# A change to a kernel

A Trainium2 kernel in Tile for eight cores. Each change is traced through the code before it is run; then its result is given, and at the end why.

## The inputs

From the reference program:

~~~python
kernel_name = 'mk_seq_postln_d2_jaxref_r8_3eb74a'
~~~

The reference program's inputs, by name, type and shape, before any split over the cores:

~~~text
L0_attn_x: bfloat16 [2, 512, 256]
L0_attn_w_q: bfloat16 [256, 256]
L0_attn_b_q: bfloat16 [256]
L0_attn_w_k: bfloat16 [256, 256]
L0_attn_b_k: bfloat16 [256]
L0_attn_w_v: bfloat16 [256, 256]
L0_attn_b_v: bfloat16 [256]
L0_attn_w_g: bfloat16 [256, 256]
L0_attn_b_g: bfloat16 [256]
L0_attn_w_o: bfloat16 [256, 256]
L0_attn_b_o: bfloat16 [256]
L0_attn_gn_weight: bfloat16 [256]
L0_attn_gn_bias: bfloat16 [256]
L0_ffn_w1: bfloat16 [704, 256]
L0_ffn_w2: bfloat16 [704, 256]
L0_ffn_w3: bfloat16 [256, 704]
L1_attn_Wq: bfloat16 [16, 256, 16]
L1_attn_bq: bfloat16 [16, 16]
L1_attn_Wk: bfloat16 [16, 256, 16]
L1_attn_bk: bfloat16 [16, 16]
L1_attn_Wv: bfloat16 [16, 256, 16]
L1_attn_bv: bfloat16 [16, 16]
L1_attn_Wo: bfloat16 [256, 256]
L1_attn_bo: bfloat16 [256]
L1_ffn_W_router: bfloat16 [8, 256]
L1_ffn_W_sgate: bfloat16 [1, 256]
L1_ffn_Ws_gate_up: bfloat16 [256, 1408]
L1_ffn_Ws_down: bfloat16 [704, 256]
L1_ffn_We_gate_up: bfloat16 [8, 256, 352]
L1_ffn_We_down: bfloat16 [8, 176, 256]
~~~

## The kernel

This version passes the check below.

~~~python
import numpy as np
from concourse import mybir
import concourse.bass as bass
from concourse.bass import RegisterHandles, RuntimeValue
BF = mybir.dt.bfloat16
F32 = mybir.dt.float32
HF = mybir.dt.float16
I32 = mybir.dt.int32
ALU = mybir.AluOpType
ACT = mybir.ActivationFunctionType
ET = mybir.EngineType
AX = mybir.AxisListType
GROUPS = [list(range(8))]
def input_shard_spec():
    eight = ("core_a", "core_b", "hbm")
    return {"L0_attn_x": ("core_a", None, None), "L0_ffn_w1": (eight, None), "L0_ffn_w2": (eight, None),
            "L0_ffn_w3": (eight, None)}
def _tables():
    hd, heads, n = 32, 8, 512
    t = np.linspace(0.0, 1.0, hd // 2).astype(np.float32)
    thetas = np.repeat((1.0 / np.float32(10000.0) ** t).astype(np.float32), 2)
    pos = (np.arange(n, dtype=np.float32)[:, None] * thetas[None, :]).astype(np.float64)
    sin, cos = np.sin(pos), np.cos(pos)
    sins = sin * np.where(np.arange(hd) % 2 == 0, -1.0, 1.0)
    gam = 1.0 - np.exp(np.linspace(np.log(1 / 32), np.log(1 / 64), heads))
    r = np.arange(128)
    gp = gam[:, None] ** r[None, :]
    gm = gam[:, None] ** (-r[None, :].astype(np.float64)) / np.sqrt(hd)
    qk = np.zeros((4, 128, 2, 2, 2, 128))
    kt = np.zeros((4, 128, 3, 2, 8, 32))
    cv = np.zeros((4, 128, 4))
    for i in range(4):
        for p in range(128):
            for g in range(2):
                h, d = g * 4 + p // 32, p % 32
                for cs, tab in enumerate((cos, sins)):
                    qk[i, p, cs, g, 0] = tab[128 * i + r, d] * gp[h]
                    qk[i, p, cs, g, 1] = tab[128 * i + r, d] * gm[h]
        for c in range(3):
            cv[i, :, c] = 1.0 if c < i else 0.0
            if c < i:
                dec = gam[None, :] ** (128 * i - (128 * c + r))[:, None] / np.sqrt(hd)
                for cs, tab in enumerate((cos, sins)):
                    kt[i, :, c, cs] = tab[128 * c:128 * c + 128][:, None, :] * dec[:, :, None]
        cv[i, :, 3] = 1e-5
    cb = np.zeros((128, 512))
    cb[:, 0:128] = np.eye(128)
    cb[:, 128:256] = (r[None, :] >= r[:, None])
    cb[:, 256:384] = (r[None, :] // 32 == r[:, None] // 32)
    cb[:, 384:512] = (r[None, :] == (r[:, None] ^ 1))
    return (qk.reshape(4 * 128, 1024).astype(np.float16), kt.reshape(4 * 128, 1536).astype(np.float16),
            cv.reshape(4 * 128, 4).astype(np.float32), cb.astype(np.float16))
def kernel(tc, ins, outs):
    with tc.manual_schedule():
        _kernel(tc, ins, outs)
def _kernel(tc, ins, outs):
    nc = tc.nc
    out = outs[0]
    V, S, G, T = nc.vector, nc.scalar, nc.gpsimd, nc.tensor
    qk_np, kt_np, cv_np, cb_np = _tables()
    qk_d = nc.inline_tensor(qk_np, name="qk_tab")
    kt_d = nc.inline_tensor(kt_np, name="kt_tab")
    cv_d = nc.inline_tensor(cv_np, name="cv_tab")
    cb_d = nc.inline_tensor(cb_np, name="cb_tab")
    with tc.sbuf_pool(name="sb", bufs=1) as P:
        psum = tc.psum_pool(name="ps", bufs=1)
        PS = psum.__enter__()
        def sb(name, shape, dt=HF):
            return P.tile(shape, dt, name=name, tag=name)
        def ps_tp(dt=HF):
            return PS.tile([128, 512 if dt == F32 else 1024], dt, name="tp", tag="tp", bufs=2)
        def ps_mm():
            return PS.tile([128, 2, 512], F32, name="mm", tag="mm", bufs=2)
        def ps_sm():
            return PS.tile([128, 512], F32, name="sm", tag="sm", bufs=2)
        SP = nc.sync
        def wload(eng, dst, name):
            eng.dma_start(out=dst, in_=ins[name].rearrange("(kc p) n -> p kc n", p=128))
        x = ins["L0_attn_x"]
        brow = sb("brow", [1, 8 * 256], BF)
        BQ, BK, BG, BO, LQ, LV, LO = range(7)
        xb = sb("xb", [128, 3, 256], BF)
        cb = sb("cb", [128, 512])
        wq = sb("wq", [128, 2, 256], BF)
        wk = sb("wk", [128, 2, 256], BF)
        wv = sb("wv", [128, 3, 256], BF)
        wg = sb("wg", [128, 2, 256], BF)
        xo = sb("xo", [128, 256], BF)
        qkt = sb("qkt", [128, 2, 512])
        ktab = sb("ktab", [128, 3, 2, 256])
        cv = sb("cv", [128, 4], F32)
        gnw = sb("gnw", [128, 256], BF)
        gnb = sb("gnb", [128, 256], BF)
        w12 = sb("w12", [88, 2, 256], BF)
        w3r = sb("w3r", [32, 704], BF)
        wo = sb("wo", [128, 2, 256], BF)
        l1w = {n: sb("l1" + n, [128, 16, 2, 16], BF) for n in ("Wq", "Wk", "Wv")}
        l1wo = sb("l1wo", [128, 2, 256], BF)
        wr = sb("wr", [9, 256], BF)
        weg = sb("weg", [128, 2, 8, 352], BF)
        wsg = sb("wsg", [128, 2, 1408], BF)
        wdn = sb("wdn", [128, 17, 256], BF)
        dum = sb("dum", [128, 1], F32)
        V.memset(dum[:], 0.0)
        zz = sb("zz", [128, 512], BF)
        V.memset(zz[:], 0.0)
        V.memset(wv[:, 2, :], 0.0)
        S.activation(dum[:], dum[:], ACT.Silu)
        SP.dma_start(out=xb[:], in_=x[0, 0:384, :].rearrange("(c p) f -> p c f", p=128))
        S.dma_start(out=cb[:], in_=cb_d[:, :])
        wload(SP, wk[:], "L0_attn_w_k")
        wload(S, wq[:], "L0_attn_w_q")
        wload(SP, wv[:, 0:2, :], "L0_attn_w_v")
        S.dma_start(out=wv[0:1, 2, :], in_=ins["L0_attn_b_v"][:].unsqueeze(0))
        SP.dma_start(out=brow[:, BK * 256:(BK + 1) * 256], in_=ins["L0_attn_b_k"][:].unsqueeze(0))
        SP.dma_start(out=brow[:, BQ * 256:(BQ + 1) * 256], in_=ins["L0_attn_b_q"][:].unsqueeze(0))
        S.dma_start(out=w12[:, 0, :], in_=ins["L0_ffn_w1"][:, :])
        SP.dma_start(out=w12[:, 1, :], in_=ins["L0_ffn_w2"][:, :])
        S.dma_start(out=w3r[:], in_=ins["L0_ffn_w3"][:, :])
        pid = G.partition_id()
        blk = pid % 4
        G.dma_start(out=xo[:], in_=x[0, bass.ds(blk * 128, 128), :])
        G.dma_start(out=cv[:], in_=cv_d[bass.ds(blk * 128, 128), :])
        G.dma_start(out=qkt[:].rearrange("p a b -> p (a b)"), in_=qk_d[bass.ds(blk * 128, 128), :])
        G.dma_start(out=ktab[:].rearrange("p a b c -> p (a b c)"), in_=kt_d[bass.ds(blk * 128, 128), :])
        wload(SP, wg[:], "L0_attn_w_g")
        SP.dma_start(out=brow[:, BG * 256:(BG + 1) * 256], in_=ins["L0_attn_b_g"][:].unsqueeze(0))
        SP.dma_start(out=gnw[:], in_=ins["L0_attn_gn_weight"][:].unsqueeze(0).broadcast_to((128, 256)))
        SP.dma_start(out=gnb[:], in_=ins["L0_attn_gn_bias"][:].unsqueeze(0).broadcast_to((128, 256)))
        wload(SP, wo[:], "L0_attn_w_o")
        SP.dma_start(out=brow[:, BO * 256:(BO + 1) * 256], in_=ins["L0_attn_b_o"][:].unsqueeze(0))
        ident = cb[:, 0:128]
        tri = cb[:, 128:256]
        bmask = cb[:, 256:384]
        swp = cb[:, 384:512]
        ones = sb("ones", [1, 128], BF)
        V.memset(ones[:], 1.0)
        onesm = sb("onesm", [128, 128], F32)
        V.memset(onesm[:], 1.0)
        eps = sb("eps", [128, 1], F32)
        V.memset(eps[:], 1e-5)
        ab = sb("ab", [128, 4], F32)
        V.memset(ab[:], 0.0)
        snd = sb("snd", [128, 608], BF)
        V.memset(snd[:], 0.0)
        va = sb("va", [128, 4, 16, 17])
        V.memset(va[:, :, :, 16:17], 1.0)
        Wq = sb("Wqz", [128, 2, 2, 256], BF)
        V.memset(Wq[:], 0.0)
        bqz = sb("bqz", [1, 2, 256], BF)
        V.memset(bqz[:], 0.0)
        vpid = V.partition_id()
        def warm(n):
            t = ps_tp(F32)
            for _ in range(n):
                T.matmul(t[:], zz[:, 0:128], zz[:], start=True, stop=True)
        def act_set(fn):
            S.activation(dum[:], eps[:], fn)
        def layernorm(psrc, dst, nm, mid=None):
            st = sb("st" + nm, [128, 6], F32)
            mv = sb("mv" + nm, [128, 2], F32)
            rs = sb("rs" + nm, [128, 1], F32)
            V.bn_stats(st[:], psrc)
            V.bn_aggr(mv[:], st[:])
            S.activation(rs[:], mv[:, 1:2], ACT.Abs_reciprocal_sqrt, bias=eps[:])
            if mid is not None:
                mid()
            pass
            V.tensor_scalar(dst, psrc, mv[:, 0:1], rs[:], ALU.subtract, ALU.mult)
        def hview(ap, d=32):
            return ap.rearrange("p (h d) -> p h d", d=d)
        xT = sb("xT", [128, 2, 512], BF)
        xoT = xT[:, :, 384:512]
        warm(6)
        identb = sb("identb", [128, 128], BF)
        V.tensor_copy(identb[:], ident)
        identb = identb[:]
        nidentb = sb("nidentb", [128, 128], BF)
        V.tensor_scalar(nidentb[:], ident, -1.0, None, ALU.mult)
        nidentb = nidentb[:]
        tp = ps_tp(BF)
        for k in range(2):
            for c in range(3):
                T.transpose(tp[:, k * 512 + c * 128:k * 512 + (c + 1) * 128], xb[:, c, k * 128:(k + 1) * 128], identb)
        V.tensor_copy(xT[:, 0, 0:384], tp[:, 0:384])
        V.tensor_copy(xT[:, 1, 0:384], tp[:, 512:896])
        tp2 = ps_tp(BF)
        for k in range(2):
            T.transpose(tp2[:, k * 128:(k + 1) * 128], xo[:, k * 128:(k + 1) * 128], identb)
        V.tensor_copy(xoT, tp2[:, 0:256].rearrange("p (k r) -> p k r", k=2))
        def brw(i, n=1):
            return brow[:, i * 256:(i + 1) * 256].unsqueeze(1).broadcast_to((1, n, 256))
        kmm = ps_mm()
        kps = kmm[:].rearrange("p a b -> p (a b)")
        for c in range(3):
            for k in range(2):
                T.matmul(kps[:, c * 256:(c + 1) * 256], xT[:, k, c * 128:(c + 1) * 128], wk[:, k, :], start=(c != 1 and k == 0), stop=False, skip_group_check=True)
        qkps = ps_sm()
        for g in range(2):
            for t, (wt, bi) in enumerate(((wq, BQ), (wk, BK))):
                o = qkps[:, g * 256 + t * 128:g * 256 + (t + 1) * 128]
                for k in range(2):
                    T.matmul(o, wt[:, k, g * 128:(g + 1) * 128], xoT[:, k, :], start=(g == 0 and t == 0 and k == 0), stop=False, skip_group_check=True)
        for t, bi in ((1, BK), (0, BQ)):
            for g in range(2):
                o = qkps[:, g * 256 + t * 128:g * 256 + (t + 1) * 128]
                T.matmul(o, brow[:, bi * 256 + g * 128:bi * 256 + (g + 1) * 128], ones[:], start=False, stop=True, skip_group_check=True)
        T.matmul(kmm[:, 0, :], ones[:], brw(BK, 2), start=False, stop=True, skip_group_check=True)
        T.matmul(kmm[:, 1, 0:256], ones[:], brw(BK), start=False, stop=True, skip_group_check=True)
        qk16 = sb("qk16", [128, 512])
        S.copy(qk16[:], qkps[:])
        qks = ps_sm()
        T.matmul(qks[:], swp, qk16[:], start=True, stop=True)
        kraw = sb("kraw", [128, 768])
        S.copy(kraw[:], kps[:, 0:768])
        scr = sb("scr", [128, 704], BF)
        for j in range(2):
            S.activation(scr[0:88, 0:256], w12[:, j, :], ACT.Abs, accum_out=ab[0:88, j:j + 1])
        S.activation(scr[0:32, :], w3r[:], ACT.Abs, accum_out=ab[0:32, 2:3])
        wvm = sb("wvm", [128, 24], F32)
        wvc = sb("wvc", [128, 3, 256])
        V.tensor_reduce(wvm[:], wv[:].rearrange("p k (h d) -> p (k h) d", d=32), axis=AX.X, op=ALU.add)
        V.tensor_scalar(wvm[:], wvm[:], 1.0 / 32, None, ALU.mult)
        G.tensor_tensor(wvc[:].rearrange("p k (h d) -> p (k h) d", d=32), wv[:].rearrange("p k (h d) -> p (k h) d", d=32),
                        wvm[:].unsqueeze(2).broadcast_to((128, 24, 32)), ALU.subtract)
        gtile = ps_tp(F32)
        gps = gtile[:, 0:256]
        for k in range(2):
            T.matmul(gps, xoT[:, k, :], wg[:, k, :], start=(k == 0), stop=False)
        T.matmul(gps, ones[:], brw(BG), start=False, stop=True)
        warm(3)
        vsm = (ps_sm(), ps_sm())
        for b in range(2):
            for c in (2 * b, 2 * b + 1):
                for k in range(2):
                    T.matmul(vsm[b][:, c % 2 * 256:(c % 2 + 1) * 256], xT[:, k, c * 128:(c + 1) * 128], wvc[:, k, :], start=(c % 2 == 0 and k == 0), stop=False, skip_group_check=True)
            T.matmul(vsm[b][:], ones[:], wvc[0:1, 2, :].unsqueeze(1).broadcast_to((1, 2, 256)), start=False, stop=True, skip_group_check=True)
        qkm = sb("qkm", [128, 2, 512])
        V.tensor_tensor(qkm[:, 0], qk16[:], qkt[:, 0], ALU.mult)
        V.tensor_tensor(qkm[:, 1], qks[:], qkt[:, 1], ALU.mult)
        qkT = sb("qkT", [128, 2, 2, 128])
        V.tensor_tensor(qkT[:].rearrange("p g t r -> p (g t r)"), qkm[:, 0], qkm[:, 1], ALU.add)
        sg = sb("sg", [128, 256])
        S.activation(sg[:], gps, ACT.Silu)
        vw = sb("vw", [128, 4, 256])
        S.copy(vw[:, 2:4, :].rearrange("p c f -> p (c f)"), vsm[1][:])
        vo = vw[:, 3, :]
        ktc = sb("ktc", [128, 3, 256])
        kts = sb("kts", [128, 3, 256])
        kt = (ktc, kts)
        V.tensor_tensor(ktc[:], kraw[:].rearrange("p (c f) -> p c f", c=3), ktab[:, :, 0, :], ALU.mult)
        ksw = kraw[:].rearrange("p (c m two) -> p c m two", c=3, two=2)
        tsw = ktab[:, :, 1, :].rearrange("p c (m two) -> p c m two", two=2)
        dsw = kts[:].rearrange("p c (m two) -> p c m two", two=2)
        for a in range(2):
            G.tensor_tensor(dsw[:, :, :, a], ksw[:, :, :, 1 - a], tsw[:, :, :, a], ALU.mult)
        abe = sb("abe", [128, 8, 4], F32)
        with tc.collective(replica_groups=GROUPS, shared_outs=[abe[:]], sems=1) as cc:
            (recv,) = cc.sems
            inc = cc.remote_dma_broadcast_einops(abe[:], ab[:], remote_sem=recv, repeat="R p f -> S p R f")
            cc.wait_inc(recv, inc, acquire=[abe[:]])
        V.tensor_copy(vw[:, 0:2, :].rearrange("p c f -> p (c f)"), vsm[0][:])
        G.memset(l1w["Wq"][0:1, 0, 0, 0:1], 0.0)
        for nme in ("Wq", "Wk", "Wv"):
            SP.dma_start(out=l1w[nme][:], in_=ins["L1_attn_" + nme].rearrange("h (p kc) d -> p h kc d", kc=2))
        for j, nme in ((LQ, "L1_attn_bq"), (LV, "L1_attn_bv")):
            SP.dma_start(out=brow[:, j * 256:(j + 1) * 256], in_=ins[nme][:, :].rearrange("h d -> (h d)").unsqueeze(0))
        SP.dma_start(out=brow[:, LO * 256:(LO + 1) * 256], in_=ins["L1_attn_bo"][:].unsqueeze(0))
        wload(SP, l1wo[:], "L1_attn_Wo")
        SP.dma_start(out=wr[0:8, :], in_=ins["L1_ffn_W_router"][:, :])
        SP.dma_start(out=wr[8:9, :], in_=ins["L1_ffn_W_sgate"][:, :])
        sgw = sb("sgw", [128, 256])
        sgb = sb("sgb", [128, 256])
        G.tensor_tensor(sgw[:], sg[:], gnw[:], ALU.mult)
        G.tensor_tensor(sgb[:], sg[:], gnb[:], ALU.mult)
        stp = [ps_mm(), ps_mm()]
        for h in range(4):
            rows = slice(32 * h, 32 * h + 32)
            for g in range(2):
                T.matmul(stp[h // 2][:, h % 2, g * 128:(g + 1) * 128], qkT[rows, g, 1, :], qkT[rows, g, 0, :], start=True, stop=True)
        gsum = ps_tp(F32)
        sps = ps_sm()
        for c in (0, 1, 2):
            if c == 2:
                T.matmul(gsum[:, 0:32], onesm[:], abe[:].rearrange("p r c -> p (r c)"), start=True, stop=True)
            for g in range(2):
                for t in range(2):
                    T.matmul(sps[:, g * 128:(g + 1) * 128], kt[t][:, c, g * 128:(g + 1) * 128], vw[:, c, g * 128:(g + 1) * 128],
                             start=(g == 0 and c == 0 and t == 0), stop=(c == 2 and t == 1), skip_group_check=True)
        warm(2)
        thr = sb("thr", [128, 2, 4], F32)
        pT = sb("pT", [128, 4, 2, 128])
        for hp in range(2):
            V.tensor_tensor(pT[:, 2 * hp:2 * hp + 2], stp[hp][:, :, 0:256].rearrange("p h (g r) -> p h g r", g=2), tri.unsqueeze(1).unsqueeze(1).broadcast_to((128, 2, 2, 128)), ALU.mult)
        act_set(ACT.Abs_reciprocal_sqrt)
        sbd = sb("sbd", [128, 2, 128])
        gs = sb("gs", [128, 4], F32)
        V.tensor_reduce(gs[:], gsum[:, 0:32].rearrange("p (r c) -> p c r", c=4), axis=AX.X, op=ALU.add)
        V.tensor_tensor(sbd[:], sps[:, 0:256].rearrange("p (g r) -> p g r", g=2), bmask.unsqueeze(1).broadcast_to((128, 2, 128)), ALU.mult)
        for s_, sgn in enumerate((1, -1)):
            V.tensor_scalar(thr[:, s_, :], gs[:], sgn * 0.5 / 180224, sgn * 0.5e-8, ALU.mult, ALU.add)
        q12 = sb("q12", [88, 2, 2, 256], BF)
        q3 = sb("q3", [32, 2, 704], BF)
        for j in range(2):
            for s_, op in enumerate((ALU.is_gt, ALU.is_lt)):
                V.tensor_scalar(q12[:, s_, j, :], w12[:, j, :], thr[0:88, s_, j:j + 1], None, op)
        ret = ps_mm()
        for g in range(2):
            T.matmul(ret[:, g, 0:128], qkT[:, g, 0, :], sbd[:, g, :], start=True, stop=False, skip_group_check=True)
            for h in range(4):
                T.matmul(ret[:, g, h * 32:(h + 1) * 32], pT[:, h, g, :], vo[:, g * 128 + h * 32:g * 128 + (h + 1) * 32],
                         start=False, stop=(h == 3), skip_group_check=True)
        aps = ps_sm()
        T.matmul(aps[:, 0:256], identb, xo[:], start=True, stop=False)
        T.matmul(aps[:, 0:256], ones[:], brw(BO), start=False, stop=False)
        qtp = ps_tp(F32)
        for j in range(2):
            for k in range(2):
                for s_, idm in enumerate((identb, nidentb)):
                    T.matmul(qtp[:, (j * 2 + k) * 88:(j * 2 + k + 1) * 88], q12[:, s_, j, k * 128:(k + 1) * 128], idm[0:88, 0:88], start=(s_ == 0), stop=(s_ == 1))
        warm(2)
        sq = sb("sq", [128, 2, 128], F32)
        ss = sb("ss", [128, 8], F32)
        u0 = sb("u0", [128, 256])
        rv = ret[:, :, 0:128]
        S.activation(sq[:], rv, ACT.Square)
        V.tensor_reduce(ss[:], sq[:].rearrange("p g (h d) -> p (g h) d", d=32), axis=AX.X, op=ALU.add)
        V.tensor_tensor(u0[:].rearrange("p (g c) -> p g c", g=2), rv, sgw[:].rearrange("p (g c) -> p g c", g=2), ALU.mult)
        S.activation(ss[:], ss[:], ACT.Abs_reciprocal_sqrt, bias=eps[:], scale=1.0 / 32)
        S.copy(snd[:, 0:352], qtp[:, 0:352])
        gate = sb("gate", [128, 256])
        V.tensor_tensor(hview(gate[:]), hview(u0[:]), ss[:].unsqueeze(2).broadcast_to((128, 8, 32)), ALU.mult)
        def transpose2(src, dst, perm=False):
            t2 = ps_tp()
            for k in range(2):
                T.transpose(t2[:, k * 128:(k + 1) * 128], src[:, k::2] if perm else src[:, k * 128:(k + 1) * 128], ident)
            V.tensor_copy(dst, t2[:, 0:256].rearrange("p (k r) -> p k r", k=2))
        gT = sb("gT", [128, 2, 128])
        for s_, op in enumerate((ALU.is_gt, ALU.is_lt)):
            V.tensor_scalar(q3[:, s_], w3r[:], thr[0:32, s_, 2:3], 0.5, op, ALU.mult)
        gtp = ps_tp(F32)
        for k in range(2):
            T.matmul(gtp[:, k * 128:(k + 1) * 128], sgb[:, k * 128:(k + 1) * 128], ident, start=(k == 0), stop=False, skip_group_check=True)
        for k in range(2):
            T.matmul(gtp[:, k * 128:(k + 1) * 128], gate[:, k * 128:(k + 1) * 128], ident, start=False, stop=True, skip_group_check=True)
        V.tensor_copy(gT[:], gtp[:, 0:256].rearrange("p (k r) -> p k r", k=2))
        qtq = ps_sm()
        for j in range(8):
            for s_, idm in enumerate((identb, nidentb)):
                T.matmul(qtq[0:88, j * 32:(j + 1) * 32], q3[:, s_, j * 88:(j + 1) * 88], idm[0:32, 0:32], start=(s_ == 0), stop=(s_ == 1))
        S.copy(snd[0:88, 352:608], qtq[0:88, 0:256])
        qall = sb("qall", [128, 8, 608], BF)
        with tc.collective(replica_groups=GROUPS, shared_outs=[qall[:]], sems=2) as cc:
            parts = [(0, 352), (352, 608)]
            incs = [cc.remote_dma_broadcast_einops(qall[:, :, a:b], snd[:, a:b], remote_sem=cc.sems[n], repeat="R p f -> S p R f") for n, (a, b) in enumerate(parts)]
            for n, (a, b) in enumerate(parts):
                cc.wait_inc(cc.sems[n], incs[n], acquire=[qall[:, :, a:b]])
        warm(1)
        for k in range(2):
            T.matmul(aps[:, 0:256], gT[:, k, :], wo[:, k, :], start=False, stop=(k == 1))
        bvt = ps_sm()
        for k in range(2):
            T.matmul(bvt[:, k:k + 1], brow[:, LV * 256 + k * 128:LV * 256 + (k + 1) * 128], ones[:, 0:1], start=True, stop=True)
        warm(4)
        x1 = sb("x1", [128, 256])
        layernorm(aps[:, 0:256], x1[:], "a")
        act_set(ACT.Exp)
        bvT = sb("bvT", [128, 2])
        def weg_load(kc):
            SP.dma_start(out=weg[:, kc], in_=ins["L1_ffn_We_gate_up"][:, kc * 128:(kc + 1) * 128, :].rearrange("e p i -> p e i"))
        V.memset(wsg[0:1, 0, 0:1], 0.0)
        SP.dma_start(out=wsg[:], in_=ins["L1_ffn_Ws_gate_up"].rearrange("(kc p) i -> p kc i", p=128))
        weg_load(0)
        x1T = sb("x1T", [128, 2, 128])
        transpose2(x1, x1T[:])
        V.tensor_copy(bvT[:], bvt[:, 0:2])
        for a in range(2):
            V.tensor_copy(bqz[:, a].rearrange("o (h d) -> o h d", h=16)[:, a::2], brow[:, LQ * 256:(LQ + 1) * 256].rearrange("o (h d) -> o h d", h=16)[:, a::2])
        th = sb("th", [88, 8, 128])
        hid = sb("hid", [88, 8, 128])
        for c in range(3):
            G.tensor_copy(va[:, c, :, 16], cv[:, c:c + 1].broadcast_to((128, 16)))
        fps = ps_sm()
        T.matmul(fps[:, 0:256], ident, x1[:], start=True, stop=False)
        for c0, n in ((0, 3), (3, 3), (6, 2)):
            if n == 3:
                h12 = ps_mm()[0:88]
            else:
                h12 = ps_tp(F32)[0:88].rearrange("p (w r) -> p w r", w=2)
            for w in range(2):
                for jj in range(n):
                    for k in range(2):
                        T.matmul(h12[:, w, jj * 128:(jj + 1) * 128], qall[:, c0 + jj, (w * 2 + k) * 88:(w * 2 + k + 1) * 88], x1T[:, k, :], start=(k == 0), stop=(k == 1))
            hc = slice(c0, c0 + n)
            S.activation(th[:, hc, :].rearrange("p a b -> p (a b)"), h12[:, 0, 0:n * 128], ACT.Tanh, scale=0.5)
            V.scalar_tensor_tensor(hid[:, hc, :].rearrange("p a b -> p (a b)"), th[:, hc, :].rearrange("p a b -> p (a b)"), 1.0, h12[:, 1, 0:n * 128], ALU.add, ALU.mult)
        q3g = qall[0:88, :, 352:608].rearrange("p r (j d) -> p j r d", d=32)
        for j in range(8):
            if j in (3, 6):
                warm(1)
            T.matmul(fps[:, 0:256], hid[:, j, :], q3g[:, j], start=False, stop=(j == 7))
        act_set(ACT.Abs_reciprocal_sqrt)
        wrt = ps_tp(BF)
        for k in range(2):
            T.transpose(wrt[:, k * 128:k * 128 + 9], wr[:, k * 128:(k + 1) * 128], identb[0:9, 0:9])
        brt = ps_sm()
        for k in range(2):
            T.matmul(brt[0:1, 256:512], bvT[:, k:k + 1], l1wo[:, k, :], start=(k == 0), stop=False)
        T.matmul(brt[0:1, 256:512], ones[:, 0:1], brow[:, LO * 256:(LO + 1) * 256], start=False, stop=True)
        wrT = sb("wrT", [128, 2, 9], BF)
        brow2 = sb("brow2", [1, 256])
        qpe = ps_mm()
        kvo = ps_mm()
        qps = (qpe[:, 0], kvo[:, 0])
        for a, q in enumerate(qps):
            for g in range(2):
                T.matmul(q[:, g * 128:(g + 1) * 128], bqz[:, a, g * 128:(g + 1) * 128], ones[:], start=(g == 0), stop=False, skip_group_check=True)
        warm(3)
        x2 = sb("x2", [128, 256])
        l1c = {}
        for a in range(2):
            G.tensor_copy(Wq[:, a].rearrange("p k (h d) -> p h k d", h=16)[:, a::2], l1w["Wq"][:, a::2])
        for nme in ("Wk", "Wv"):
            l1c[nme] = sb("l1c" + nme, [128, 2, 256], BF)
            G.tensor_copy(l1c[nme][:].rearrange("p k (h d) -> p h k d", h=16), l1w[nme][:])
        Wk, Wv = l1c["Wk"], l1c["Wv"]
        def small_copies():
            V.tensor_copy(wrT[:], wrt[:, 0:256].rearrange("p (k e) -> p k e", k=2)[:, :, 0:9])
            V.tensor_copy(brow2[:], brt[0:1, 256:512])
        layernorm(fps[:, 0:256], x2[:], "b", small_copies)
        act_set(ACT.Exp)
        x2T = sb("x2T", [128, 2, 128])
        transpose2(x2, x2T[:], perm=True)
        every = sb("every", [128, 8, 256])
        with tc.collective(replica_groups=GROUPS, shared_outs=[every[:]], sems=1) as cc:
            (recv,) = cc.sems
            inc = cc.remote_dma_broadcast_einops(every[:], x2T[:].rearrange("p k r -> p (k r)"), remote_sem=recv, repeat="R p f -> S p R f")
            cc.wait_inc(recv, inc, acquire=[every[:]])
        def qproj(a):
            for g in range(2):
                for k in range(2):
                    T.matmul(qps[a][:, g * 128:(g + 1) * 128], Wq[:, a, k, g * 128:(g + 1) * 128], x2T[:, k, :], start=False, stop=(g == 1 and k == 1), skip_group_check=True)
        qproj(0)
        kpo = ps_tp(F32)
        for g in range(2):
            for k in range(2):
                T.matmul(kpo[:, g * 128:(g + 1) * 128], Wk[:, k, g * 128:(g + 1) * 128], x2T[:, k, :], start=(k == 0), stop=(k == 1))
        qproj(1)
        qz = sb("qz", [128, 2, 2, 128])
        kTo = sb("kTo", [128, 2, 128])
        V.tensor_copy(qz[:, :, 0, :], qps[0][:, 0:256].rearrange("p (g r) -> p g r", g=2))
        S.copy(kTo[:], kpo[:, 0:256].rearrange("p (g r) -> p g r", g=2))
        S.copy(qz[:, :, 1, :], qps[1][:, 0:256].rearrange("p (g r) -> p g r", g=2))
        kTg = sb("kTg", [128, 2, 384])
        pr = sb("pr", [128, 4, 16, 128], BF)
        vops = ps_tp(F32)
        for k in range(2):
            T.matmul(vops[:, 0:256], x2T[:, k, :], Wv[:, k, :], start=(k == 0), stop=(k == 1))
        def scores(uu, jp, kTx):
            sp = ps_mm()
            for b in range(2):
                rows = slice(64 * jp + 32 * b, 64 * jp + 32 * b + 32)
                for g in range(2):
                    T.matmul(sp[:, b, g * 256:(g + 1) * 256], kTx[rows, g, :], qz[rows, g], start=True, stop=True)
            dst = pr[:, uu, jp * 8:(jp + 1) * 8, :]
            S.activation(dst.rearrange("p (b h) r -> p b (h r)", b=2), sp[:], ACT.Exp, scale=0.25)
        def hidx(h):
            return h % 8 // 2 * 4 + h // 8 * 2 + h % 2
        yps = ps_sm()
        T.matmul(yps[:, 0:272], zz[0:1, 0:128], zz[0:1, 128:400], start=True, stop=False, skip_group_check=True)
        def kgather(c):
            kg = ps_tp(F32)
            for g in range(2):
                for k in range(2):
                    T.matmul(kg[:, g * 128:(g + 1) * 128], Wk[:, k, g * 128:(g + 1) * 128], xg[:, c, k, :], start=(k == 0), stop=(k == 1))
            V.tensor_copy(kTg[:, :, c * 128:(c + 1) * 128], kg[:, 0:256].rearrange("p (g r) -> p g r", g=2))
        ops = ps_sm()
        def warm_ops(n):
            for _ in range(n):
                T.matmul(ops[:], zz[:, 0:128], zz[:], start=True, stop=True)
        def pv(uu, yps, jps=(0, 1)):
            for jp in jps:
                for h in [h for h in range(16) if h % 8 // 4 == jp]:
                    T.matmul(yps[:, h * 17:(h + 1) * 17], pr[:, uu, hidx(h), :], va[:, uu, h, :], start=False,
                             stop=(uu == 2 and jp == 1), skip_group_check=True)
        def vproj(uu):
            vp = ps_tp(F32)
            for k in range(2):
                T.matmul(vp[:, 0:256], xg[:, uu, k, :], Wv[:, k, :], start=(k == 0), stop=(k == 1))
            V.tensor_scalar(va[:, uu, :, 0:16], hview(vp[:, 0:256], 16), cv[:, uu:uu + 1], None, ALU.mult)
        scores(3, 0, kTo)
        scores(3, 1, kTo)
        warm_ops(2)
        xg = sb("xg", [128, 3, 2, 128])
        src = every[:, bass.ds((vpid // 4) * 4, 3), :]
        V.tensor_copy(xg[:, 0].rearrange("p k t -> p (k t)"), src[:, 0, :])
        kgather(0)
        warm_ops(1)
        V.tensor_copy(xg[:, 1:3].rearrange("p r k t -> p r (k t)"), src[:, 1:3, :])
        V.memset(weg[0:1, 1, 0, 0:1], 0.0)
        weg_load(1)
        SP.dma_start(out=wdn[:, 0:11, :], in_=ins["L1_ffn_We_down"].rearrange("e i h -> (e i) h").rearrange("(ch p) h -> p ch h", p=128))
        SP.dma_start(out=wdn[:, 11:16, :], in_=ins["L1_ffn_Ws_down"][0:640, :].rearrange("(ch p) h -> p ch h", p=128))
        SP.dma_start(out=wdn[0:64, 16, :], in_=ins["L1_ffn_Ws_down"][640:704, :])
        scores(0, 0, kTg[:, :, 0:128])
        kgather(1)
        warm_ops(1)
        scores(0, 1, kTg[:, :, 0:128])
        V.tensor_copy(va[:, 3, :, 0:16], hview(vops[:, 0:256], 16))
        def causal(jp):
            dst = pr[:, 3, jp * 8:(jp + 1) * 8, :]
            V.tensor_tensor(dst, dst, tri.unsqueeze(1).broadcast_to((128, 8, 128)), ALU.mult)
        scores(1, 0, kTg[:, :, 128:256])
        kgather(2)
        warm_ops(1)
        causal(0)
        scores(1, 1, kTg[:, :, 128:256])
        vproj(0)
        T.matmul(ops[:, 0:256], ident, x2[:], start=True, stop=False)
        T.matmul(ops[:, 0:256], ones[:], brow2[:], start=False, stop=False)
        causal(1)
        scores(2, 0, kTg[:, :, 256:384])
        vproj(1)
        scores(2, 1, kTg[:, :, 256:384])
        pv(0, yps)
        vproj(2)
        pv(3, yps)
        pv(1, yps)
        pv(2, yps, (0,))
        pv(2, yps, (1,))
        act_set(ACT.Abs_reciprocal_sqrt)
        warm(3)
        ok = sb("ok", [128, 32])
        okc = sb("okc", [128, 1], F32)
        def attention_out(yps, ops, ok):
            rl = sb("rl", [128, 16], F32)
            yv = yps[:, 0:272].rearrange("p (h d) -> p h d", d=17)
            V.reciprocal(rl[:], yv[:, :, 16])
            yn = sb("yn", [128, 256])
            V.tensor_tensor(hview(yn[:], 16), yv[:, :, 0:16], rl[:].unsqueeze(2).broadcast_to((128, 16, 16)), ALU.mult)
            if ok is not None:
                V.tensor_scalar(ok[:, 0:16], yv[:, :, 16], 1e-30, None, ALU.is_gt)
                V.scalar_tensor_tensor(ok[:, 16:32], yv[:, :, 16], 1e30, ok[:, 0:16], ALU.is_lt, ALU.mult, accum_out=okc[:])
            yT = sb("yT", [128, 2, 128])
            transpose2(yn, yT[:])
            for k in range(2):
                T.matmul(ops[:, 0:256], yT[:, k, :], l1wo[:, k, :], start=False, stop=(k == 1))
            warm(4)
            xc = sb("xc", [128, 256])
            x3 = sb("x3", [128, 256])
            st = sb("stc", [128, 6], F32)
            mv = sb("mvc", [128, 2], F32)
            rs = sb("rsc", [128, 1], F32)
            V.bn_stats(st[:], ops[:, 0:256])
            V.bn_aggr(mv[:], st[:])
            S.activation(rs[:], mv[:, 1:2], ACT.Abs_reciprocal_sqrt, bias=eps[:])
            V.tensor_scalar(xc[:], ops[:, 0:256], mv[:, 0:1], None, ALU.subtract)
            pass
            return xc, x3, rs
        def moe(xcr, mps, mid):
            xc, x3, rs = xcr
            x3T = sb("x3T", [128, 2, 128])
            transpose2(xc, x3T[:])
            rps = ps_tp(F32)
            for k in range(2):
                T.matmul(rps[:, 0:9], x3T[:, k, :], wrT[:, k, :], start=(k == 0), stop=(k == 1))
            lg = sb("lg", [128, 9], F32)
            top = sb("top", [128, 8], F32)
            nmh = sb("nmh", [128, 1], F32)
            tt = sb("tt", [128, 9], F32)
            den = sb("den", [128, 1], F32)
            cw = sb("cw", [128, 9], F32)
            pe = sb("pe", [128, 8], F32)
            rd = sb("rd", [128, 8], F32)
            hm = sb("hm", [128, 2112])
            sl = sb("sl", [128, 2112])
            hT = sb("hT", [128, 17, 128])
            def gate_up(*es):
                for e in es:
                    gu = ps_g()
                    for k in range(2):
                        T.matmul(gu[:, 0:352], x3T[:, k, :], weg[:, k, e, :], start=(k == 0), stop=(k == 1))
                    o = e * 176
                    S.activation(sl[:, o:o + 176], gu[:, 0:176], ACT.Silu, scale=rs[:])
                    V.scalar_tensor_tensor(hm[:, o:o + 176], sl[:, o:o + 176], cw[:, e:e + 1], gu[:, 176:352], ALU.mult, ALU.mult)
            def shared_up(b):
                gu = [ps_g(), ps_g()]
                for t in range(2):
                    for k in range(2):
                        T.matmul(gu[t][:, 0:352], x3T[:, k, :], wsg[:, k, t * 704 + b * 352:t * 704 + (b + 1) * 352], start=(k == 0), stop=(k == 1))
                o = 1408 + b * 352
                S.activation(sl[:, o:o + 352], gu[0][:, 0:352], ACT.Silu, scale=rs[:])
                V.scalar_tensor_tensor(hm[:, o:o + 352], sl[:, o:o + 352], cw[:, 8:9], gu[1][:, 0:352], ALU.mult, ALU.mult)
            def hT_t(c0, n):
                t2 = ps_tp()
                for c in range(n):
                    wdt = 64 if c0 + c == 16 else 128
                    T.transpose(t2[0:wdt, c * 128:(c + 1) * 128], hm[:, (c0 + c) * 128:(c0 + c) * 128 + wdt], ident)
                return c0, n, t2
            def hT_c(part, f=S.copy):
                c0, n, t2 = part
                nf = n - 1 if c0 + n == 17 else n
                f(hT[:, c0:c0 + nf, :], t2[:, 0:nf * 128].rearrange("p (c r) -> p c r", c=nf))
                if nf < n:
                    f(hT[0:64, 16, :], t2[0:64, nf * 128:n * 128])
            def down(c0, n):
                for c in range(c0, c0 + n):
                    wdt = 64 if c == 16 else 128
                    T.matmul(mps[:, 0:256], hT[0:wdt, c, :], wdn[0:wdt, c, :], start=False, stop=(c == 10))
            V.tensor_scalar(lg[:], rps[:, 0:9], rs[:], None, ALU.mult)
            V.max(top[:], lg[:, 0:8])
            V.tensor_scalar(nmh[:], top[:, 0:1], -0.5, None, ALU.mult)
            rsh = sb("rsh", [128, 1], F32)
            V.tensor_scalar(rsh[:], rs[:], 0.5, None, ALU.mult)
            mid()
            S.activation(tt[:, 8:9], lg[:, 8:9], ACT.Tanh, scale=0.5)
            S.activation(tt[:, 0:8], lg[:, 0:8], ACT.Tanh, scale=0.5, bias=nmh[:])
            V.tensor_scalar(cw[:, 8:9], tt[:, 8:9], 1.0, rsh[:], ALU.add, ALU.mult)
            V.tensor_scalar(rd[:], tt[:, 0:8], -1.0, 1.0, ALU.mult, ALU.add)
            V.reciprocal(rd[:], rd[:])
            shared_up(0)
            V.scalar_tensor_tensor(pe[:], tt[:, 0:8], 1.0, rd[:], ALU.add, ALU.mult, accum_out=den[:])
            V.reciprocal(den[:], den[:])
            V.scalar_tensor_tensor(cw[:, 0:8], lg[:, 0:8], top[:, 1:2], pe[:], ALU.is_ge, ALU.mult)
            shared_up(1)
            V.tensor_scalar(cw[:, 0:8], cw[:, 0:8], den[:], rs[:], ALU.mult, ALU.mult)
            G.tensor_scalar(x3[:], xc[:], rs[:], None, ALU.mult)
            gate_up(0, 1)
            p11 = hT_t(11, 2)
            gate_up(2)
            hT_c(p11)
            gate_up(3)
            p13 = hT_t(13, 4)
            gate_up(4)
            hT_c(p13)
            gate_up(5)
            p0 = hT_t(0, 2)
            gate_up(6)
            hT_c(p0)
            T.matmul(mps[:, 0:256], ident, x3[:], start=True, stop=False)
            down(11, 2)
            gate_up(7)
            p2 = hT_t(2, 3)
            hT_c(p2)
            down(13, 4)
            p5 = hT_t(5, 3)
            hT_c(p5)
            p8 = hT_t(8, 1)
            down(0, 2)
            hT_c(p8)
            p9 = hT_t(9, 2)
            hT_c(p9)
            down(2, 3)
            down(5, 3)
            down(8, 1)
            down(9, 2)
        x3 = attention_out(yps, ops, ok)
        act_set(ACT.Silu)
        psum.__exit__(None, None, None)
        psum = tc.psum_pool(name="ps2", bufs=1, reuse_waits="tile")
        PS = psum.__enter__()
        def ps_tp(dt=HF):
            return PS.tile([128, 512 if dt == F32 else 1024], dt, name="tp", tag="tp", bufs=3)
        def ps_g():
            return PS.tile([128, 512], F32, name="gb", tag="gb", bufs=4)
        mps = PS.tile([128, 512], F32, name="sm", tag="sm", bufs=1)
        okp = ps_tp(F32)
        T.matmul(okp[0:1, 0:1], okc[:], onesm[:, 0:1], start=True, stop=True)
        okf = sb("okf", [1, 1], I32)
        def read_flag():
            V.tensor_copy(okf[:], okp[0:1, 0:1])
        moe(x3, mps, read_flag)
        others = (ET.DVE, ET.PE, ET.Pool, ET.SP)
        act_set(ACT.Abs_reciprocal_sqrt)
        good = [nc.values_load(okf[0:1, 0:1], engines=others, min_val=0, max_val=2048)]
        x4 = sb("x4", [128, 256], BF)
        layernorm(mps[:, 0:256], x4[:], "d")
        good.append(nc.values_load(okf[0:1, 0:1], engines=(ET.Activation,), min_val=0, max_val=2048))
        good = RuntimeValue.of_register_unchecked(RegisterHandles([h for g in good for h in g.val.handles]), min_val=0, max_val=2048)
        with tc.If(good < 2048, preferred_fallthrough_block=False):
            mk = sb("mk", [128, 512], F32)
            for c in range(3):
                V.tensor_scalar(mk[:, c * 128:(c + 1) * 128], cv[:, c:c + 1].broadcast_to((128, 128)), 1.0, 1e30, ALU.subtract, ALU.mult)
            V.tensor_tensor(mk[:, 384:512], tri, ident, ALU.subtract)
            V.tensor_scalar(mk[:, 384:512], mk[:, 384:512], -1e30, None, ALU.mult)
            sm = sb("smx", [128, 512], F32)
            nm = sb("nmx", [128, 1], F32)
            pm = sb("pmx", [128, 512], BF)
            act_set(ACT.Exp)
            for h in range(16):
                g, hh = h // 8, h % 8
                sc = ps_g()
                rows = slice(hh // 2 * 32, hh // 2 * 32 + 32)
                T.matmul(sc[:, 0:384], qz[rows, g, hh % 2, :], kTg[rows, g, :], start=True, stop=True)
                T.matmul(sc[:, 384:512], qz[rows, g, hh % 2, :], kTo[rows, g, :], start=True, stop=True)
                V.tensor_tensor(sm[:], sc[:], mk[:], ALU.add)
                V.tensor_reduce(nm[:], sm[:], axis=AX.X, op=ALU.max)
                V.tensor_scalar(nm[:], nm[:], -0.25, None, ALU.mult)
                S.activation(pm[:], sm[:], ACT.Exp, scale=0.25, bias=nm[:])
                pt = ps_tp(BF)
                for c in range(4):
                    T.transpose(pt[:, c * 128:(c + 1) * 128], pm[:, c * 128:(c + 1) * 128], identb)
                V.tensor_copy(pr[:, :, hidx(h), :], pt[:, 0:512].rearrange("p (c r) -> p c r", c=4))
            yps2 = ps_g()
            T.matmul(yps2[:, 0:272], zz[0:1, 0:128], zz[0:1, 128:400], start=True, stop=False, skip_group_check=True)
            for c in (3, 0, 1, 2):
                pv(c, yps2)
            ops2 = ps_g()
            T.matmul(ops2[:, 0:256], ident, x2[:], start=True, stop=False)
            T.matmul(ops2[:, 0:256], ones[:], brow2[:], start=False, stop=False)
            act_set(ACT.Abs_reciprocal_sqrt)
            x3 = attention_out(yps2, ops2, None)
            act_set(ACT.Silu)
            moe(x3, mps, lambda: None)
            act_set(ACT.Abs_reciprocal_sqrt)
            layernorm(mps[:, 0:256], x4[:], "d")
        outr = out.rearrange("b (r p) f -> p (b r) f", p=128)
        fin = sb("fin", [128, 8, 256], BF)
        NP = 4
        w = 128 // NP
        with tc.collective(replica_groups=GROUPS, shared_outs=[fin[:]], sems=NP) as cc:
            incs = [cc.remote_dma_broadcast_einops(fin[n * w:(n + 1) * w], x4[n * w:(n + 1) * w, :], remote_sem=cc.sems[n], repeat="R p f -> S p R f") for n in range(NP)]
            for n in range(NP):
                cc.wait_inc(cc.sems[n], incs[n], acquire=[fin[n * w:(n + 1) * w]])
                (SP if n % 2 == 0 else S).dma_start(out=outr[n * w:(n + 1) * w], in_=fin[n * w:(n + 1) * w])
        psum.__exit__(None, None, None)
~~~

## The check

Each version is built for the chip and then run in the instruction-level simulator with its race detector on. The run must end, and the outputs must be finite and agree with the reference within bounds. A version can fail by a data race, a semaphore race, a deadlock, NaN or inf, wrong values, a read of memory that it has not written, or a refusal by the build. The simulator fills memory that was never written with NaN and refuses most reads of bytes that still belong to an earlier tile. Tile gives a tile its slot at its first write; tiles of one tag take their slots in the order in which the code first writes them, while other ready work may be reordered; a deadlock over slots is found when the kernel is built.

## Change 1, to the kernel above

~~~diff
--- before.py
+++ after.py
@@ -209,6 +209,7 @@
         T.matmul(kmm[:, 1, 0:256], ones[:], brw(BK), start=False, stop=True, skip_group_check=True)
         qk16 = sb("qk16", [128, 512])
         S.copy(qk16[:], qkps[:])
+        warm(2)
         qks = ps_sm()
         T.matmul(qks[:], swp, qk16[:], start=True, stop=True)
         kraw = sb("kraw", [128, 768])
@@ -221,14 +222,8 @@
         wvc = sb("wvc", [128, 3, 256])
         V.tensor_reduce(wvm[:], wv[:].rearrange("p k (h d) -> p (k h) d", d=32), axis=AX.X, op=ALU.add)
         V.tensor_scalar(wvm[:], wvm[:], 1.0 / 32, None, ALU.mult)
-        G.tensor_tensor(wvc[:].rearrange("p k (h d) -> p (k h) d", d=32), wv[:].rearrange("p k (h d) -> p (k h) d", d=32),
+        V.tensor_tensor(wvc[:].rearrange("p k (h d) -> p (k h) d", d=32), wv[:].rearrange("p k (h d) -> p (k h) d", d=32),
                         wvm[:].unsqueeze(2).broadcast_to((128, 24, 32)), ALU.subtract)
-        gtile = ps_tp(F32)
-        gps = gtile[:, 0:256]
-        for k in range(2):
-            T.matmul(gps, xoT[:, k, :], wg[:, k, :], start=(k == 0), stop=False)
-        T.matmul(gps, ones[:], brw(BG), start=False, stop=True)
-        warm(3)
         vsm = (ps_sm(), ps_sm())
         for b in range(2):
             for c in (2 * b, 2 * b + 1):
@@ -240,8 +235,6 @@
         V.tensor_tensor(qkm[:, 1], qks[:], qkt[:, 1], ALU.mult)
         qkT = sb("qkT", [128, 2, 2, 128])
         V.tensor_tensor(qkT[:].rearrange("p g t r -> p (g t r)"), qkm[:, 0], qkm[:, 1], ALU.add)
-        sg = sb("sg", [128, 256])
-        S.activation(sg[:], gps, ACT.Silu)
         vw = sb("vw", [128, 4, 256])
         S.copy(vw[:, 2:4, :].rearrange("p c f -> p (c f)"), vsm[1][:])
         vo = vw[:, 3, :]
@@ -252,8 +245,8 @@
         ksw = kraw[:].rearrange("p (c m two) -> p c m two", c=3, two=2)
         tsw = ktab[:, :, 1, :].rearrange("p c (m two) -> p c m two", two=2)
         dsw = kts[:].rearrange("p c (m two) -> p c m two", two=2)
-        for a in range(2):
-            G.tensor_tensor(dsw[:, :, :, a], ksw[:, :, :, 1 - a], tsw[:, :, :, a], ALU.mult)
+        G.tensor_tensor(dsw[:, :, :, 0], ksw[:, :, :, 1], tsw[:, :, :, 0], ALU.mult)
+        V.tensor_tensor(dsw[:, :, :, 1], ksw[:, :, :, 0], tsw[:, :, :, 1], ALU.mult)
         abe = sb("abe", [128, 8, 4], F32)
         with tc.collective(replica_groups=GROUPS, shared_outs=[abe[:]], sems=1) as cc:
             (recv,) = cc.sems
@@ -269,41 +262,50 @@
         wload(SP, l1wo[:], "L1_attn_Wo")
         SP.dma_start(out=wr[0:8, :], in_=ins["L1_ffn_W_router"][:, :])
         SP.dma_start(out=wr[8:9, :], in_=ins["L1_ffn_W_sgate"][:, :])
-        sgw = sb("sgw", [128, 256])
-        sgb = sb("sgb", [128, 256])
-        G.tensor_tensor(sgw[:], sg[:], gnw[:], ALU.mult)
-        G.tensor_tensor(sgb[:], sg[:], gnb[:], ALU.mult)
         stp = [ps_mm(), ps_mm()]
         for h in range(4):
             rows = slice(32 * h, 32 * h + 32)
             for g in range(2):
                 T.matmul(stp[h // 2][:, h % 2, g * 128:(g + 1) * 128], qkT[rows, g, 1, :], qkT[rows, g, 0, :], start=True, stop=True)
+        gtile = ps_tp(F32)
+        gps = gtile[:, 0:256]
+        for k in range(2):
+            T.matmul(gps, xoT[:, k, :], wg[:, k, :], start=(k == 0), stop=False)
+        T.matmul(gps, ones[:], brw(BG), start=False, stop=True)
+        warm(2)
         gsum = ps_tp(F32)
         sps = ps_sm()
         for c in (0, 1, 2):
-            if c == 2:
-                T.matmul(gsum[:, 0:32], onesm[:], abe[:].rearrange("p r c -> p (r c)"), start=True, stop=True)
             for g in range(2):
                 for t in range(2):
                     T.matmul(sps[:, g * 128:(g + 1) * 128], kt[t][:, c, g * 128:(g + 1) * 128], vw[:, c, g * 128:(g + 1) * 128],
                              start=(g == 0 and c == 0 and t == 0), stop=(c == 2 and t == 1), skip_group_check=True)
+        T.matmul(gsum[:, 0:32], onesm[:], abe[:].rearrange("p r c -> p (r c)"), start=True, stop=True)
         warm(2)
         thr = sb("thr", [128, 2, 4], F32)
         pT = sb("pT", [128, 4, 2, 128])
         for hp in range(2):
             V.tensor_tensor(pT[:, 2 * hp:2 * hp + 2], stp[hp][:, :, 0:256].rearrange("p h (g r) -> p h g r", g=2), tri.unsqueeze(1).unsqueeze(1).broadcast_to((128, 2, 2, 128)), ALU.mult)
+        sgw = sb("sgw", [128, 256])
+        sg = sb("sg", [128, 256])
+        S.activation(sg[:], gps, ACT.Silu)
+        sgb = sb("sgb", [128, 256])
+        G.tensor_tensor(sgw[:], sg[:], gnw[:], ALU.mult)
+        G.tensor_tensor(sgb[:], sg[:], gnb[:], ALU.mult)
         act_set(ACT.Abs_reciprocal_sqrt)
         sbd = sb("sbd", [128, 2, 128])
         gs = sb("gs", [128, 4], F32)
+        V.tensor_tensor(sbd[:], sps[:, 0:256].rearrange("p (g r) -> p g r", g=2), bmask.unsqueeze(1).broadcast_to((128, 2, 128)), ALU.mult)
         V.tensor_reduce(gs[:], gsum[:, 0:32].rearrange("p (r c) -> p c r", c=4), axis=AX.X, op=ALU.add)
-        V.tensor_tensor(sbd[:], sps[:, 0:256].rearrange("p (g r) -> p g r", g=2), bmask.unsqueeze(1).broadcast_to((128, 2, 128)), ALU.mult)
         for s_, sgn in enumerate((1, -1)):
             V.tensor_scalar(thr[:, s_, :], gs[:], sgn * 0.5 / 180224, sgn * 0.5e-8, ALU.mult, ALU.add)
         q12 = sb("q12", [88, 2, 2, 256], BF)
         q3 = sb("q3", [32, 2, 704], BF)
-        for j in range(2):
-            for s_, op in enumerate((ALU.is_gt, ALU.is_lt)):
-                V.tensor_scalar(q12[:, s_, j, :], w12[:, j, :], thr[0:88, s_, j:j + 1], None, op)
+        def quant(j, s_):
+            V.tensor_scalar(q12[:, s_, j, :], w12[:, j, :], thr[0:88, s_, j:j + 1], None, (ALU.is_gt, ALU.is_lt)[s_])
+        quant(0, 0)
+        quant(0, 1)
+        quant(1, 0)
         ret = ps_mm()
         for g in range(2):
             T.matmul(ret[:, g, 0:128], qkT[:, g, 0, :], sbd[:, g, :], start=True, stop=False, skip_group_check=True)
@@ -313,12 +315,6 @@
         aps = ps_sm()
         T.matmul(aps[:, 0:256], identb, xo[:], start=True, stop=False)
         T.matmul(aps[:, 0:256], ones[:], brw(BO), start=False, stop=False)
-        qtp = ps_tp(F32)
-        for j in range(2):
-            for k in range(2):
-                for s_, idm in enumerate((identb, nidentb)):
-                    T.matmul(qtp[:, (j * 2 + k) * 88:(j * 2 + k + 1) * 88], q12[:, s_, j, k * 128:(k + 1) * 128], idm[0:88, 0:88], start=(s_ == 0), stop=(s_ == 1))
-        warm(2)
         sq = sb("sq", [128, 2, 128], F32)
         ss = sb("ss", [128, 8], F32)
         u0 = sb("u0", [128, 256])
@@ -326,6 +322,13 @@
         S.activation(sq[:], rv, ACT.Square)
         V.tensor_reduce(ss[:], sq[:].rearrange("p g (h d) -> p (g h) d", d=32), axis=AX.X, op=ALU.add)
         V.tensor_tensor(u0[:].rearrange("p (g c) -> p g c", g=2), rv, sgw[:].rearrange("p (g c) -> p g c", g=2), ALU.mult)
+        quant(1, 1)
+        qtp = ps_tp(F32)
+        for j in range(2):
+            for k in range(2):
+                for s_, idm in enumerate((identb, nidentb)):
+                    T.matmul(qtp[:, (j * 2 + k) * 88:(j * 2 + k + 1) * 88], q12[:, s_, j, k * 128:(k + 1) * 128], idm[0:88, 0:88], start=(s_ == 0), stop=(s_ == 1))
+        warm(3)
         S.activation(ss[:], ss[:], ACT.Abs_reciprocal_sqrt, bias=eps[:], scale=1.0 / 32)
         S.copy(snd[:, 0:352], qtp[:, 0:352])
         gate = sb("gate", [128, 256])
@@ -336,14 +339,16 @@
                 T.transpose(t2[:, k * 128:(k + 1) * 128], src[:, k::2] if perm else src[:, k * 128:(k + 1) * 128], ident)
             V.tensor_copy(dst, t2[:, 0:256].rearrange("p (k r) -> p k r", k=2))
         gT = sb("gT", [128, 2, 128])
-        for s_, op in enumerate((ALU.is_gt, ALU.is_lt)):
-            V.tensor_scalar(q3[:, s_], w3r[:], thr[0:32, s_, 2:3], 0.5, op, ALU.mult)
+        V.tensor_scalar(q3[:, 0], w3r[:], thr[0:32, 0, 2:3], 0.5, ALU.is_gt, ALU.mult)
         gtp = ps_tp(F32)
         for k in range(2):
             T.matmul(gtp[:, k * 128:(k + 1) * 128], sgb[:, k * 128:(k + 1) * 128], ident, start=(k == 0), stop=False, skip_group_check=True)
         for k in range(2):
             T.matmul(gtp[:, k * 128:(k + 1) * 128], gate[:, k * 128:(k + 1) * 128], ident, start=False, stop=True, skip_group_check=True)
         V.tensor_copy(gT[:], gtp[:, 0:256].rearrange("p (k r) -> p k r", k=2))
+        V.tensor_scalar(q3[:, 1], w3r[:], thr[0:32, 1, 2:3], 0.5, ALU.is_lt, ALU.mult)
+        for k in range(2):
+            T.matmul(aps[:, 0:256], gT[:, k, :], wo[:, k, :], start=False, stop=(k == 1))
         qtq = ps_sm()
         for j in range(8):
             for s_, idm in enumerate((identb, nidentb)):
@@ -355,9 +360,6 @@
             incs = [cc.remote_dma_broadcast_einops(qall[:, :, a:b], snd[:, a:b], remote_sem=cc.sems[n], repeat="R p f -> S p R f") for n, (a, b) in enumerate(parts)]
             for n, (a, b) in enumerate(parts):
                 cc.wait_inc(cc.sems[n], incs[n], acquire=[qall[:, :, a:b]])
-        warm(1)
-        for k in range(2):
-            T.matmul(aps[:, 0:256], gT[:, k, :], wo[:, k, :], start=False, stop=(k == 1))
         bvt = ps_sm()
         for k in range(2):
             T.matmul(bvt[:, k:k + 1], brow[:, LV * 256 + k * 128:LV * 256 + (k + 1) * 128], ones[:, 0:1], start=True, stop=True)
~~~

### Trace

1. Hunks in order.
 a. `warm(2)` added before `qks`: one extra `tp` tile.
 b. `wvc` subtract moves from GpSimd to Vector; the gate block (`gtile`, `warm(3)`) leaves this place.
 c. `sg` activation leaves this place.
 d. The `kts` writes split: column parity 0 on GpSimd, parity 1 on Vector.
 e. `sgw`, `sgb` leave; `gtile` and `warm(2)` come after `stp`; the `gsum` matmul moves after all `sps` matmuls; `sg`, `sgw`, `sgb` come after `pT`; `sbd` goes before `gs`; `quant` replaces the double loop with three calls.
 f. `qtp` block leaves its place; the fourth `quant`, `qtp` and `warm(3)` follow `u0`.
 g. `q3` splits around `gT`; the `aps`/`wo` matmuls move before `qtq`; `warm(1)` is removed.

2. PSUM capacity: `tp` 2 banks, `mm` 2 tiles of 2 banks, `sm` 2 banks, in all 8 banks of 2 KiB. No `bufs` value changes, so only lifetimes matter.

3. `tp` first writes, new order: warm6, `tp`, `tp2`, warm2, `gtile`, warm2, `gsum`, warm2, `qtp`, warm3, `gtp`. Call the slots A and B: warm6 A, `tp` B, `tp2` A. The new warm needs B, freed by the two copies into `xT[:, 0, 0:384]` and `xT[:, 1, 0:384]`. These are Vector work that depends only on the transposes. `gtile` takes A after the `xoT` copy. The next warm takes B, with no reader.

4. Can `gsum` or the warm after it wait for ever? If `gsum` reuses B at once, `gtile` holds A and `gsum` holds B when `warm(2)` wants a slot. The readers `S.activation(sg[:], gps, ACT.Silu)` and the `gs` reduce stand later in the text. The Silu needs the gate matmuls, which precede the warm on TensorE, and ahead of it ScalarE has `qk16`, `kraw`, three Abs and the `vw[:, 2:4]` copy. The last needs `vsm[1]`, also earlier on TensorE. No ScalarE item before the Silu needs the warm. On Vector, `gs` needs `gsum`, again earlier. If `gsum` takes A instead, it waits for the same Silu. Either assignment has no cycle. A first write standing before the text of the releasing reader is already resolved in the `sm` tag: `vsm[1]` needs a slot while `qks` and `vsm[0]` are read only later in the text. The release edge does exist, since Vector reaches `qkm[:, 1]` without waiting on `vsm`.

5. Does putting `wvc` on Vector break that last chain? Vector now runs reduce, scale, subtract, `qkm` 0, `qkm` 1. `vsm[0]` waits for the subtract; `vsm[1]` waits for `qkm` 1. Neither Vector item waits on a `vsm` matmul. The subtract waits on `wv` loads and the early memset of chunk 2, which are independent of it. Operands: bf16 SBUF, fp32 SBUF broadcast, fp16 output, all starting at partition 0. The Trainium skill's page "VectorE: DVE Perf Modes" describes a hang only when two SBUF tensor inputs start in different quadrants; here they share quadrant 0.

6. `kts` from two engines: GpSimd writes even columns 0, 2, ..., 254 for c = 0..2, Vector writes odd columns 1, 3, ..., 255. Elements are 2 bytes, so the even write covers bytes 0-1, 4-5, and the odd one bytes 2-3, 6-7: disjoint to the last pair at 508-509 and 510-511. Parity 1 reads `ksw[..., 0]` and `tsw[..., 1]`, matching the old `1 - a` with a = 1. The t = 1 matmuls read whole rows and so depend on both writers. A strided write beside another engine's elements also appears in `va`, where GpSimd writes column 16 and Vector columns 0:16. No bytes are shared, hence no race on them.

7. `sps` and `gsum`: for `sps` the start flag is set only at g=0, c=0, t=0. That clears the bank's bits, and g=1's first matmul overwrites since its bits are clear. The middle trip c=1 adds to both column groups, and the last is c=2, t=1 with stop. `gsum` sits in another tag's bank with its own start, so moving it out of the loop leaves both sums the same. It still waits for `abe`.

8. Moved `sg`: readers are `sgw` and `sgb` on GpSimd, then `u0` and the `gtp` matmul. All stand after the new activation. GpSimd reaches them after the `abe` collective, which sends `ab`, written by the three Abs activations; peers' sends need nothing from the gate. So `u0` waits on `sgw`, which waits on Silu, which waits on `gtile`: all earlier on their queues. Tables: Silu precedes `act_set(ACT.Abs_reciprocal_sqrt)`; the two functions are separate activations and their order changes only loads.

9. Quantization: calls are (j,s) = (0,0), (0,1), (1,0), (1,1). Each writes `q12[:, s_, j, :]` from `thr[0:88, s_, j:j + 1]`, is_gt for 0 and is_lt for 1, exactly the old set. The fourth stands before `qtp`, whose 8 matmuls read all four. `thr` is written for both signs before. `gs` moves behind `sbd` but before `thr`.

10. `qtp` placement: it needs a `tp` slot. The preceding warm has no reader and `gsum` is freed by `gs`. `warm(3)` takes the other slot, `gtp` then takes the warm's slot while `qtp` is held for `S.copy(snd[:, 0:352], ...)`. ScalarE does Square, the reciprocal root and then this copy. Square needs `ret`; the root needs `ss` from Vector, which needs Square. Vector's `quant(1, 1)` after `u0` needs only `thr`. No cycle.

11. `ret` needs an `mm` slot. `stp` holds both, released by `pT` on Vector. `pT` precedes `sbd` and does not need `ret`.

12. `aps` moved: `sm` order remains `sps`, `aps`, `qtq`, `bvt`. The `aps` group opens with `identb`, adds `BO`, then adds two `wo` products, stop on k=1. `gT` is written from `gtp` before. `qtq` uses the slot released by `sbd`, never the `aps` bank, which stays live until the layernorm. Is `q3[:, 1]` written in time? Vector writes it right after `gT`, and the `qtq` matmuls come later and depend on it. The wo matmuls wait on `gT`, which does not wait on `qtq`.

13. Removed `warm(1)`: its tile had no reader. The later `warm(4)` and `transpose2` find `gtp` released by the `gT` copy and `qtp` by the `snd` copy. The waits on `qall` stay inside the collective; matmuls on `h12` still acquire it. Semaphore counts and collectives are unchanged.

14. Weighing: every moved read keeps its writer ahead, sums keep their terms and flags, and banks stay separate. The riskiest new access is `V.tensor_tensor(dsw[:, :, :, 1], ...)` beside the GpSimd parity-0 write, closed by disjoint bytes. Next is the `tp` slot for the warm after `gsum`, closed by the Silu activation depending only on earlier TensorE work. The forecast is a pass.

Verdict before the run: it passes the check (chance of passing: 90 in 100).

### Result

The version passed the check.

## Why change 1 passed

A near version read memory that it had not written, or went out of bounds:

~~~text
concourse.bass_interp.WorkerFailure: Worker process crashed during simulation: 1 (exit code 1), 2 (exit code 1), 3 (exit code 1), 4 (exit code 1), 6 (exit code 1), 7 (exit code 1), 8 (exit code 1)
Worker 1 raised RuntimeError: Attempt to read data for sbuf tensor q12_331 (id: 61) accessed memory that's uninitialized
(The other workers' errors are in this exception's `raised`, and on stderr.)
~~~

From that version to this one:

~~~diff
--- before.py
+++ after.py
@@ -316,10 +316,4 @@
         T.matmul(aps[:, 0:256], identb, xo[:], start=True, stop=False)
         T.matmul(aps[:, 0:256], ones[:], brw(BO), start=False, stop=False)
-        qtp = ps_tp(F32)
-        for j in range(2):
-            for k in range(2):
-                for s_, idm in enumerate((identb, nidentb)):
-                    T.matmul(qtp[:, (j * 2 + k) * 88:(j * 2 + k + 1) * 88], q12[:, s_, j, k * 128:(k + 1) * 128], idm[0:88, 0:88], start=(s_ == 0), stop=(s_ == 1))
-        warm(2)
         sq = sb("sq", [128, 2, 128], F32)
         ss = sb("ss", [128, 8], F32)
@@ -330,4 +324,10 @@
         V.tensor_tensor(u0[:].rearrange("p (g c) -> p g c", g=2), rv, sgw[:].rearrange("p (g c) -> p g c", g=2), ALU.mult)
         quant(1, 1)
+        qtp = ps_tp(F32)
+        for j in range(2):
+            for k in range(2):
+                for s_, idm in enumerate((identb, nidentb)):
+                    T.matmul(qtp[:, (j * 2 + k) * 88:(j * 2 + k + 1) * 88], q12[:, s_, j, k * 128:(k + 1) * 128], idm[0:88, 0:88], start=(s_ == 0), stop=(s_ == 1))
+        warm(3)
         S.activation(ss[:], ss[:], ACT.Abs_reciprocal_sqrt, bias=eps[:], scale=1.0 / 32)
         S.copy(snd[:, 0:352], qtp[:, 0:352])
~~~

The easiest place to break is the split of the sign tests into `quant` calls. The old double loop wrote all four parts of `q12` before `qtp`. The new text calls `quant(0, 0)`, `quant(0, 1)` and `quant(1, 0)` early and delays `quant(1, 1)` until after `u0`.

In the near version the `qtp` block stood before `sq`, ahead of that call. Its j=1 matmuls with `nidentb` read `q12[:, 1, 1, ...]`, which nothing had written. The message names `q12_331` as an uninitialized SBUF tensor; it does not name the instruction, so the first such read, j=1, k=0, s_=1, is likely.

The deciding rule comes from the code and the message: Tile tracks dependencies in traced order, so a read traced before its writer gets no wait for it. Here `quant(1, 1)` stands directly before `qtp = ps_tp(F32)`, so all eight matmuls follow all four writers.

The other moves keep their writers ahead too: `sg` is written before `sgw` and `sgb`, and `sgw` before `u0`. `gT` is written before the `wo` matmuls, and `q3[:, 1]` before `qtq`. The two `dsw` writers touch alternate 2-byte elements.

The trace in hindsight. The forecast was right. Step 9 decided it: it lists the four (j, s_) writes, places the fourth before `qtp`, and counts 8 matmuls that read them, which is exactly the order the near version lacked. It does not single this out as the riskiest point; step 14 gives that rank to the `dsw` pair and then the `tp` slot. That the kernel was built settles the doubts about slots in steps 4, 10 and 11; the run settles, for the simulator, the doubt about the two writers of `kts` in step 6. Step 10 names one slot choice for `gtp`; the printed code does not fix it, and the other choice only waits for the `snd` copy. Chip behaviour: not run.

To carry over. When a loop that fills a buffer is split into calls and one call is postponed, list every index of the buffer and check that each is written in the code's order before the first matmul that reads it.
